# A hand-synchronised, software-pipelined two-layer hypergraph convolution with residual layer norm, written across all five instruction queues

A Trainium2 kernel in raw Bass, reviewed for correctness before it was run.

## The reference

~~~python
import numpy as np
import jax
import jax.numpy as jnp
def _softmax(x, axis=-1):
    return jax.nn.softmax(x, axis=axis)
def _gelu(x):
    return jax.nn.gelu(x, approximate=True)
def _silu(x):
    return jax.nn.silu(x)
def _sigmoid(x):
    return jax.nn.sigmoid(x)
def _layernorm(x, axis=-1, eps=1e-05):
    m = jnp.mean(x, axis=axis, keepdims=True)
    v = jnp.var(x, axis=axis, keepdims=True)
    return (x - m) / jnp.sqrt(v + eps)
def _scatter_add(tgt, idx, src, axis=0):
    return tgt.at[idx].add(src)
def _segment_sum(src, seg, n):
    return jax.ops.segment_sum(src, seg, n)
kernel_name = 'mk_adj_resnorm_d1_adj_r2_140dd7'
def setup_inputs(seed: int=0):
    np.random.seed(seed)
    _w = jnp.asarray
    def _rec_inputs():
        import jax
        import jax.numpy as jnp
        _gk = jax.random.key(seed)
        x = 7.22e-05 + 1 * jax.random.normal(jax.random.fold_in(_gk, 1), (32, 256, 256), jnp.float32)
        _w = (1.0 + jnp.arange(256, dtype=jnp.float32)) ** (-0.5)
        _w = _w / _w.mean()
        _pij = jnp.clip(0.03125 * _w[:, None] * _w[None, :], 0.0, 1.0)
        _a = jax.random.uniform(jax.random.fold_in(_gk, 2), (32, 256, 256)) < _pij
        _a = jnp.logical_or(_a, jnp.swapaxes(_a, -1, -2))
        _a = jnp.logical_or(_a, jnp.eye(256, dtype=bool))
        _af = _a.astype(jnp.float32)
        _af = _af * jax.random.uniform(jax.random.fold_in(_gk, 3), (32, 256, 256), jnp.float32, 0.05, 1)
        adj = _af
        return (x, adj)
    x, adj = _rec_inputs()
    def _L0_gnn_setup():
        import jax, jax.numpy as jnp
        import numpy as np
        EPS_LN = 1e-05
        def hypergraph_conv(x, adj, W, b):
            N, C, _ = adj.shape
            H = (adj != 0).astype(x.dtype)
            w = adj.reshape(N, -1)[:, :C]
            xw = jnp.einsum('ncd,hd->nch', x, W)
            Dn = jnp.einsum('nce,ne->nc', H, w)
            Dn = jnp.where(Dn > 0, 1.0 / Dn, 0.0)
            Be = H.sum(axis=1)
            Be = jnp.where(Be > 0, 1.0 / Be, 0.0)
            m = Be[:, :, None] * jnp.einsum('nce,nch->neh', H, xw)
            out = Dn[:, :, None] * jnp.einsum('nce,neh->nch', H, m)
            return out + b
        def layer_norm(x, g, b):
            mu = jnp.mean(x, axis=-1, keepdims=True)
            var = jnp.var(x, axis=-1, keepdims=True)
            return (x - mu) * jax.lax.rsqrt(var + EPS_LN) * g + b
        key = jax.random.key(seed)
        ks = jax.random.split(key, 4)
        N, C, Din, Dh, Dout = (16, 512, 256, 512, 256)
        x = jax.random.normal(ks[0], (N, C, Din), dtype=jnp.float32)
        adj = jax.random.uniform(ks[1], (N, C, C), dtype=jnp.float32, minval=0.1, maxval=1.0)
        W1 = jax.random.normal(ks[2], (Dh, Din), dtype=jnp.float32) * (1.0 / np.sqrt(Din))
        b1 = jnp.zeros((Dh,), dtype=jnp.float32)
        gamma = jnp.ones((Dh,), dtype=jnp.float32)
        beta = jnp.zeros((Dh,), dtype=jnp.float32)
        W2 = jax.random.normal(ks[3], (Dout, Dh), dtype=jnp.float32) * (1.0 / np.sqrt(Dh))
        b2 = jnp.zeros((Dout,), dtype=jnp.float32)
        return {'x': x, 'adj': adj, 'W1': W1, 'b1': b1, 'gamma': gamma, 'beta': beta, 'W2': W2, 'b2': b2}
    _L0_gnn_all = _L0_gnn_setup()
    _L0_gnn_in = {k: v for k, v in _L0_gnn_all.items() if k in ('W1', 'b1', 'gamma', 'beta', 'W2', 'b2')}
    del _L0_gnn_all
    return {'x': x, 'adj': adj, 'L0_gnn_W1': _L0_gnn_in['W1'], 'L0_gnn_b1': _L0_gnn_in['b1'], 'L0_gnn_gamma': _L0_gnn_in['gamma'], 'L0_gnn_beta': _L0_gnn_in['beta'], 'L0_gnn_W2': _L0_gnn_in['W2'], 'L0_gnn_b2': _L0_gnn_in['b2']}
def reference(x, adj, L0_gnn_W1, L0_gnn_b1, L0_gnn_gamma, L0_gnn_beta, L0_gnn_W2, L0_gnn_b2):
    import jax
    import jax.numpy as jnp
    def _L0_gnn_ref(x, adj, W1, b1, gamma, beta, W2, b2):
        import jax, jax.numpy as jnp
        import numpy as np
        EPS_LN = 1e-05
        def hypergraph_conv(x, adj, W, b):
            N, C, _ = adj.shape
            H = (adj != 0).astype(x.dtype)
            w = adj.reshape(N, -1)[:, :C]
            xw = jnp.einsum('ncd,hd->nch', x, W)
            Dn = jnp.einsum('nce,ne->nc', H, w)
            Dn = jnp.where(Dn > 0, 1.0 / Dn, 0.0)
            Be = H.sum(axis=1)
            Be = jnp.where(Be > 0, 1.0 / Be, 0.0)
            m = Be[:, :, None] * jnp.einsum('nce,nch->neh', H, xw)
            out = Dn[:, :, None] * jnp.einsum('nce,neh->nch', H, m)
            return out + b
        def layer_norm(x, g, b):
            mu = jnp.mean(x, axis=-1, keepdims=True)
            var = jnp.var(x, axis=-1, keepdims=True)
            return (x - mu) * jax.lax.rsqrt(var + EPS_LN) * g + b
        h = jax.nn.relu(hypergraph_conv(x, adj, W1, b1))
        h = layer_norm(h, gamma, beta)
        y = hypergraph_conv(h, adj, W2, b2)
        return y + x
    x = _layernorm(x + _L0_gnn_ref(x, adj, L0_gnn_W1, L0_gnn_b1, L0_gnn_gamma, L0_gnn_beta, L0_gnn_W2, L0_gnn_b2), axis=-1)
    return x
_drawn_inputs = setup_inputs
def setup_inputs(seed=0):
    import zlib
    import numpy as np
    out = dict(_drawn_inputs(seed))
    spreads = {'L0_gnn_b1': (0.0, 0.1),
     'L0_gnn_gamma': (1.0, 0.2),
     'L0_gnn_beta': (0.0, 0.1),
     'L0_gnn_b2': (0.0, 0.1)}
    factors = {}
    for name, (base, spread) in spreads.items():
        noise = np.random.default_rng([zlib.crc32(name.encode()), seed]).standard_normal(out[name].shape)
        drawn = base * np.exp(spread * noise) if base else spread * noise
        out[name] = jnp.asarray(drawn.astype(out[name].dtype))
    for name, factor in factors.items():
        out[name] = (out[name] * factor).astype(out[name].dtype)
    return out
~~~

## The kernel

A first version; none has passed the check yet.

The kernel runs 32 graphs through two hypergraph convolutions, a hidden layer norm and a residual layer norm. Neighbouring graphs overlap: while graph i is in its hidden and projection stages, graph i+1 is loaded, transposed and aggregated, and graph i-1 finishes its second convolution. Each fp32 operand is split into an f32r high part and a low remainder, so the fast matmul format keeps nearly full precision. ScalarE makes the high parts, VectorE and GpSimd make the low parts and statistics, and semaphores alone order the engines around a three-slot ring.

~~~python
import concourse.bass as bass
from concourse import mybir
from contextlib import ExitStack
def hypergraph_kernel(nc, x, adj, w1, b1, gamma, beta, w2, b2, out):
    f32 = mybir.dt.float32
    f32r = mybir.dt.float32r
    ALU = mybir.AluOpType
    ACT = mybir.ActivationFunctionType
    AX = mybir.AxisListType
    P = nc.NUM_PARTITIONS
    N, C, D = x.shape
    DH = w1.shape[0]
    B = C // P
    HB = DH // P
    EPS = 1e-5
    TINY = 1.2e-38
    RING = 3
    LOOPS = (N - 2) // RING
    C_LOADS = 4 + B
    W2T_DONE = 2 * B
    assert (B, HB) == (2, 4) and 1 + RING * LOOPS == N - 1
    x_rows = x.rearrange("n (p b) d -> n p b d", b=B)
    adj_rows = adj.rearrange("n (p b) e -> n p b e", b=B)
    out_rows = out.rearrange("n (p b) d -> n p b d", b=B)
    ctx = ExitStack()
    with ctx:
        def sb(name, shape, dt=f32):
            return ctx.enter_context(nc.sbuf_tensor(name, shape, dt))
        def ps(name, shape):
            return ctx.enter_context(nc.psum_tensor(name, shape, f32))
        def sem(name):
            return ctx.enter_context(nc.semaphore(name))
        ident = sb("ident", [P, P])
        w1_nat = sb("w1_nat", [P, HB, D])
        w2_nat = sb("w2_nat", [P, B, DH])
        w1t_hi = sb("w1t_hi", [P, B, DH], f32r)
        w1t_lo = sb("w1t_lo", [P, B, DH], f32r)
        w2t = sb("w2t", [P, HB, D])
        w2g_hi = sb("w2g_hi", [P, HB, D], f32r)
        w2g_lo = sb("w2g_lo", [P, HB, D], f32r)
        gamma_col = sb("gamma_col", [P, HB])
        beta_col = sb("beta_col", [P, HB])
        beta_wide = sb("beta_wide", [P, HB, P])
        ones = sb("ones", [P, P])
        b1_all = sb("b1_all", [P, DH])
        b2_all = sb("b2_all", [P, B, D])
        bias_rows = sb("bias_rows", [P, D], f32r)
        averager = sb("averager", [P, P], f32r)
        row0_nat = sb("row0_nat", [N, C])
        row0_hi = sb("row0_hi", [P, B, N, 2], f32r)
        minus_half = sb("minus_half", [P, B])
        adj_in = sb("adj_in", [P, RING, B, C])
        x_in = sb("x_in", [P, RING, B, D])
        H = sb("H", [P, RING, B, C], f32r)
        HT = sb("HT", [P, RING, B, C], f32r)
        skip = sb("skip", [P, RING, B, D])
        counts = sb("counts", [P, RING, 2, B])
        recips = sb("recips", [P, RING, 2, B])
        dn = sb("dn", [P, RING, B])
        clamp = sb("clamp", [P, 2, B])
        x_hi = sb("x_hi", [P, B, D], f32r)
        x_lo = sb("x_lo", [P, B, D], f32r)
        m_hi = sb("m_hi", [P, B, D], f32r)
        m_lo = sb("m_lo", [P, B, D], f32r)
        a_hi = sb("a_hi", [P, B, C], f32r)
        a_lo = sb("a_lo", [P, B, C], f32r)
        pre = sb("pre", [P, B, DH])
        act_h = sb("act_h", [P, B, DH])
        norm_h = sb("norm_h", [P, B, DH])
        bn_h = sb("bn_h", [P, B, 6])
        mv_h = sb("mv_h", [P, B, 2])
        var_h = sb("var_h", [P, B])
        rstd_h = sb("rstd_h", [P, B])
        minus_mean_h = sb("minus_mean_h", [P, B])
        t_hi = sb("t_hi", [P, B, HB, P], f32r)
        t_lo = sb("t_lo", [P, B, HB, P], f32r)
        y_hi = sb("y_hi", [P, B, D], f32r)
        y_lo = sb("y_lo", [P, B, D], f32r)
        p_hi = sb("p_hi", [P, B, D], f32r)
        p_lo = sb("p_lo", [P, B, D], f32r)
        res = sb("res", [P, B, D])
        bn_o = sb("bn_o", [P, B, 6])
        mv_o = sb("mv_o", [P, B, 2])
        var_o = sb("var_o", [P, B])
        rstd_o = sb("rstd_o", [P, B])
        minus_mean_o = sb("minus_mean_o", [P, B])
        fin = sb("fin", [P, B, D])
        ht_ps = ps("ht_ps", [P, B, C])
        deg_ps = ps("deg_ps", [P, B, C])
        ma_ps = ps("ma_ps", [P, B, C])
        ypo_ps = ps("ypo_ps", [P, B, D])
        z_ps = ps("z_ps", [P, B, DH])
        t_ps = ps("t_ps", [P, B, HB, P])
        w_in = sem("w_in")
        c_in = sem("c_in")
        setup_pool = sem("setup_pool")
        setup_pe = sem("setup_pe")
        setup_act = sem("setup_act")
        setup_dve = sem("setup_dve")
        row0_steps = sem("row0_steps")
        bias_steps = sem("bias_steps")
        adj_loaded = [sem(f"adj_loaded{r}") for r in range(RING)]
        x_loaded = [sem(f"x_loaded{r}") for r in range(RING)]
        h_made = sem("h_made")
        xhi_made = sem("xhi_made")
        xlo_made = sem("xlo_made")
        skip_half = sem("skip_half")
        skip_made = sem("skip_made")
        ht_turned = sem("ht_turned")
        ht_made = sem("ht_made")
        m_done = sem("m_done")
        deg_done = sem("deg_done")
        deg_summed = sem("deg_summed")
        clamped = sem("clamped")
        recip_made = sem("recip_made")
        dn_made = sem("dn_made")
        mhi_made = sem("mhi_made")
        mlo_made = sem("mlo_made")
        a_done = sem("a_done")
        ahi_made = sem("ahi_made")
        alo_made = sem("alo_made")
        z_done = sem("z_done")
        pre_made = sem("pre_made")
        relu_made = sem("relu_made")
        bnh_made = sem("bnh_made")
        mvh_made = sem("mvh_made")
        rstdh_steps = sem("rstdh_steps")
        norm_made = sem("norm_made")
        t_turned = sem("t_turned")
        thi_made = sem("thi_made")
        tlo_made = sem("tlo_made")
        y_done = sem("y_done")
        yhi_made = sem("yhi_made")
        ylo_made = sem("ylo_made")
        p_done = sem("p_done")
        phi_made = sem("phi_made")
        plo_made = sem("plo_made")
        o_done = sem("o_done")
        res_made = sem("res_made")
        bno_made = sem("bno_made")
        mvo_made = sem("mvo_made")
        rstdo_steps = sem("rstdo_steps")
        fin_made = sem("fin_made")
        stored = sem("stored")
        def read(cut):
            return cut.bitcast(f32)
        block = ctx.enter_context(nc.Block())
        @block.sync
        def _(sp):
            sp.dma_start(w1_nat[:], w1.rearrange("(b p) d -> p b d", p=P)).then_inc(w_in, 16)
            sp.dma_start(w2_nat[:], w2.rearrange("(b p) h -> p b h", p=P)).then_inc(w_in, 16)
            def load(n, r, again):
                if again:
                    sp.wait_ge(h_made, n - RING + 1)
                sp.dma_start(adj_in[:, r], adj_rows[n]).then_inc(adj_loaded[r], 16)
                if again:
                    sp.wait_ge(xhi_made, n - RING + 1)
                    sp.wait_ge(xlo_made, n - RING + 1)
                    sp.wait_ge(skip_made, n - RING + 1)
                sp.dma_start(x_in[:, r], x_rows[n]).then_inc(x_loaded[r], 16)
            def store(n):
                sp.wait_ge(fin_made, 2 * (n + 1))
                sp.dma_start(out_rows[n], fin[:]).then_inc(stored, 16)
            for n in range(RING):
                load(n, n, False)
            with sp.Fori(1, N // RING) as j:
                for c in range(RING):
                    load(RING * j + c, c, True)
                    store(RING * j + c - RING)
            for n in range(RING * (N // RING), N):
                load(n, n % RING, True)
                store(n - RING)
            for n in range(N - RING, N):
                store(n)
            sp.wait_ge(stored, 16 * N)
        @block.gpsimd
        def _(pool):
            pool.memset(ident[:], 0.0).then_inc(setup_pool, 1)
            pool.memset(ones[:], 1.0).then_inc(setup_pool, 1)
            pool.memset(minus_half[:], -0.5).then_inc(setup_pool, 1)
            pool.wait_ge(setup_pool, 3)
            pool.affine_select(out=ident[:], in_=ident[:], compare_op=ALU.not_equal, fill=1.0, base=0,
                               pattern=[[-1, P]], channel_multiplier=1).then_inc(setup_pool, 1)
            pool.wait_ge(c_in, 16 * C_LOADS)
            def cut_x(n, r, arrived):
                pool.wait_ge(x_loaded[r], arrived)
                pool.wait_ge(xhi_made, n + 1)
                pool.wait_ge(m_done, n)
                pool.tensor_tensor(x_lo[:], x_in[:, r], read(x_hi[:]), ALU.subtract).then_inc(xlo_made, 1)
            def add_skip(n, r, reused):
                if reused:
                    pool.wait_ge(res_made, B * (n - 1))
                pool.tensor_tensor(skip[:, r], x_in[:, r], b2_all[:], ALU.add).then_inc(skip_half, 1)
                pool.wait_ge(skip_half, n + 1)
                pool.tensor_tensor(skip[:, r], skip[:, r], x_in[:, r], ALU.add).then_inc(skip_made, 1)
            def normalise_hidden(n, b, reused):
                k = B * n + b
                pool.wait_ge(mvh_made, k + 1)
                pool.wait_ge(setup_pool, 1)
                pool.tensor_scalar(var_h[:, b:b + 1], mv_h[:, b, 1:2], EPS, None, ALU.add).then_inc(rstdh_steps, 1)
                pool.wait_ge(rstdh_steps, 3 * k + 1)
                pool.tensor_tensor(rstd_h[:, b:b + 1], var_h[:, b:b + 1], minus_half[:, 0:1],
                                   ALU.pow).then_inc(rstdh_steps, 1)
                pool.tensor_scalar(minus_mean_h[:, b:b + 1], mv_h[:, b, 0:1], -1.0, None,
                                   ALU.mult).then_inc(rstdh_steps, 1)
                pool.wait_ge(rstdh_steps, 3 * k + 3)
                if reused:
                    pool.wait_ge(t_turned, k - 1)
                pool.wait_ge(setup_pool, 1)
                pool.tensor_scalar(norm_h[:, b], act_h[:, b], minus_mean_h[:, b:b + 1], rstd_h[:, b:b + 1],
                                   ALU.add, ALU.mult).then_inc(norm_made, 1)
            def normalise_out(n):
                pool.wait_ge(mvo_made, B * (n + 1))
                pool.wait_ge(setup_pool, 1)
                pool.tensor_scalar(var_o[:], mv_o[:, :, 1], EPS, None, ALU.add).then_inc(rstdo_steps, 1)
                pool.wait_ge(rstdo_steps, 3 * n + 1)
                pool.tensor_tensor(rstd_o[:], var_o[:], minus_half[:], ALU.pow).then_inc(rstdo_steps, 1)
                pool.tensor_scalar(minus_mean_o[:], mv_o[:, :, 0], -1.0, None, ALU.mult).then_inc(rstdo_steps, 1)
                pool.wait_ge(rstdo_steps, 3 * n + 3)
                pool.wait_ge(stored, 16 * n)
                pool.wait_ge(setup_pool, 1)
                for b in range(B):
                    pool.tensor_scalar(fin[:, b], res[:, b], minus_mean_o[:, b:b + 1], rstd_o[:, b:b + 1],
                                       ALU.add, ALU.mult).then_inc(fin_made, 1)
            def step(j, c, first=False, last=False):
                i = RING * j + c
                if not first:
                    normalise_out(i - 1)
                if not last:
                    cut_x(i + 1, (c + 1) % RING, 16 * (j + (c + 1) // RING + 1))
                add_skip(i, c % RING, not first)
                normalise_hidden(i, 0, not first)
                normalise_hidden(i, 1, not first)
            cut_x(0, 0, 16)
            step(0, 0, first=True)
            with pool.Fori(0, LOOPS) as j:
                for c in range(1, RING + 1):
                    step(j, c)
            step(LOOPS, 1, last=True)
            normalise_out(N - 1)
        @block.scalar
        def _(act):
            act.dma_start(b1_all[:], b1.partition_broadcast(P)).then_inc(c_in, 16)
            for b in range(B):
                act.dma_start(b2_all[:, b], b2.partition_broadcast(P)).then_inc(c_in, 16)
            act.dma_start(gamma_col[:], gamma.rearrange("(b p) -> p b", p=P),
                          allow_slow_non_contiguous=True).then_inc(c_in, 16)
            act.dma_start(beta_col[:], beta.rearrange("(b p) -> p b", p=P),
                          allow_slow_non_contiguous=True).then_inc(c_in, 16)
            act.dma_start(row0_nat[:], adj[:, 0, :]).then_inc(c_in, 16)
            def cut_x(n, r, arrived):
                act.wait_ge(x_loaded[r], arrived)
                act.wait_ge(m_done, n)
                act.activation(x_hi[:], x_in[:, r], ACT.Copy).then_inc(xhi_made, 1)
            def keep_ht(n, r):
                act.wait_ge(ht_turned, n + 1)
                for b in range(B):
                    act.activation(HT[:, r, b], ht_ps[:, b], ACT.Copy,
                                   accum_out=counts[:, r, 0, b:b + 1]).then_inc(ht_made, 1)
            def cut_m(n, r):
                act.wait_ge(m_done, n + 1)
                act.wait_ge(recip_made, n + 1)
                act.wait_ge(a_done, n)
                for b in range(B):
                    act.activation(m_hi[:, b], ma_ps[:, b], ACT.Copy,
                                   scale=recips[:, r, 0, b:b + 1]).then_inc(mhi_made, 1)
            def cut_a(n):
                act.wait_ge(a_done, n + 1)
                act.wait_ge(z_done, B * n)
                act.activation(a_hi[:], ma_ps[:], ACT.Copy).then_inc(ahi_made, 1)
            def relu(n, b, reused):
                act.wait_ge(pre_made, B * n + b + 1)
                if reused:
                    act.wait_ge(norm_made, B * n + b - 1)
                act.activation(act_h[:, b], pre[:, b], ACT.Relu).then_inc(relu_made, 1)
            def cut_t(n, b):
                act.wait_ge(t_turned, B * n + b + 1)
                act.wait_ge(y_done, n)
                act.activation(t_hi[:, b], t_ps[:, b], ACT.Copy).then_inc(thi_made, 1)
            def cut_y(n):
                act.wait_ge(y_done, n + 1)
                act.wait_ge(p_done, n)
                act.activation(y_hi[:], ypo_ps[:], ACT.Copy).then_inc(yhi_made, 1)
            def cut_p(n, r):
                act.wait_ge(p_done, n + 1)
                act.wait_ge(o_done, n)
                for b in range(B):
                    act.activation(p_hi[:, b], ypo_ps[:, b], ACT.Copy,
                                   scale=recips[:, r, 0, b:b + 1]).then_inc(phi_made, 1)
            def step(j, c, first=False, last=False):
                i = RING * j + c
                if not first:
                    cut_y(i - 1)
                if not last:
                    cut_x(i + 1, (c + 1) % RING, 16 * (j + (c + 1) // RING + 1))
                relu(i, 0, not first)
                relu(i, 1, not first)
                if not first:
                    cut_p(i - 1, (c - 1) % RING)
                if not last:
                    keep_ht(i + 1, (c + 1) % RING)
                    cut_m(i + 1, (c + 1) % RING)
                cut_t(i, 0)
                cut_t(i, 1)
                if not last:
                    cut_a(i + 1)
            cut_x(0, 0, 16)
            for b in range(B):
                act.wait_ge(setup_pe, b + 1)
                act.activation(w1t_hi[:, b], z_ps[:, b], ACT.Copy).then_inc(setup_act, 1)
            act.wait_ge(c_in, 16 * C_LOADS)
            act.wait_ge(setup_dve, W2T_DONE)
            for b in range(HB):
                act.activation(w2g_hi[:, b], w2t[:, b], ACT.Copy,
                               scale=gamma_col[:, b:b + 1]).then_inc(setup_act, 1)
            keep_ht(0, 0)
            cut_m(0, 0)
            cut_a(0)
            step(0, 0, first=True)
            with act.Fori(0, LOOPS) as j:
                for c in range(1, RING + 1):
                    step(j, c)
            step(LOOPS, 1, last=True)
            cut_y(N - 1)
            cut_p(N - 1, (N - 1) % RING)
        @block.vector
        def _(dve):
            def make_h(n, r, arrived, reused):
                dve.wait_ge(adj_loaded[r], arrived)
                if reused:
                    dve.wait_ge(p_done, n - RING + 1)
                dve.tensor_scalar(H[:, r], adj_in[:, r], 0.0, None, ALU.not_equal).then_inc(h_made, 1)
            def reciprocals(n, r):
                dve.wait_ge(deg_done, n + 1)
                dve.tensor_reduce(counts[:, r, 1], deg_ps[:, :, 0:2], AX.X, ALU.add).then_inc(deg_summed, 1)
                dve.wait_ge(deg_summed, n + 1)
                dve.wait_ge(ht_made, B * (n + 1))
                dve.tensor_scalar(clamp[:], counts[:, r], TINY, None, ALU.max).then_inc(clamped, 1)
                dve.wait_ge(clamped, n + 1)
                dve.reciprocal(recips[:, r], clamp[:]).then_inc(recip_made, 1)
                dve.wait_ge(recip_made, n + 1)
                dve.scalar_tensor_tensor(out=dn[:, r], in0=counts[:, r, 1], scalar=0.0, in1=recips[:, r, 1],
                                         op0=ALU.is_gt, op1=ALU.mult).then_inc(dn_made, 1)
            def cut_m(n, r):
                for b in range(B):
                    dve.wait_ge(mhi_made, B * n + b + 1)
                    dve.scalar_tensor_tensor(out=m_lo[:, b], in0=ma_ps[:, b], scalar=recips[:, r, 0, b:b + 1],
                                             in1=read(m_hi[:, b]), op0=ALU.mult,
                                             op1=ALU.subtract).then_inc(mlo_made, 1)
            def cut_a(n):
                dve.wait_ge(ahi_made, n + 1)
                dve.tensor_tensor(a_lo[:], ma_ps[:], read(a_hi[:]), ALU.subtract).then_inc(alo_made, 1)
            def scale_z(n, r, b, reused):
                dve.wait_ge(z_done, B * n + b + 1)
                dve.wait_ge(dn_made, n + 1)
                if reused:
                    dve.wait_ge(relu_made, B * n + b - 1)
                dve.scalar_tensor_tensor(out=pre[:, b], in0=z_ps[:, b], scalar=dn[:, r, b:b + 1],
                                         in1=b1_all[:], op0=ALU.mult, op1=ALU.add).then_inc(pre_made, 1)
            def hidden_moments(n, b, reused):
                k = B * n + b + 1
                dve.wait_ge(relu_made, k)
                dve.bn_stats(bn_h[:, b], act_h[:, b]).then_inc(bnh_made, 1)
                dve.wait_ge(bnh_made, k)
                if reused:
                    dve.wait_ge(norm_made, k - B)
                dve.wait_ge(setup_dve, 1)
                dve.bn_aggr(mv_h[:, b], bn_h[:, b]).then_inc(mvh_made, 1)
            def cut_t(n, b):
                dve.wait_ge(thi_made, B * n + b + 1)
                dve.tensor_tensor(t_lo[:, b], t_ps[:, b], read(t_hi[:, b]), ALU.subtract).then_inc(tlo_made, 1)
            def cut_y(n):
                dve.wait_ge(yhi_made, n + 1)
                dve.tensor_tensor(y_lo[:], ypo_ps[:], read(y_hi[:]), ALU.subtract).then_inc(ylo_made, 1)
            def cut_p(n, r):
                for b in range(B):
                    dve.wait_ge(phi_made, B * n + b + 1)
                    dve.scalar_tensor_tensor(out=p_lo[:, b], in0=ypo_ps[:, b], scalar=recips[:, r, 0, b:b + 1],
                                             in1=read(p_hi[:, b]), op0=ALU.mult,
                                             op1=ALU.subtract).then_inc(plo_made, 1)
            def finish(n, r):
                dve.wait_ge(o_done, n + 1)
                dve.wait_ge(skip_made, n + 1)
                dve.wait_ge(fin_made, B * n)
                for b in range(B):
                    dve.scalar_tensor_tensor(out=res[:, b], in0=ypo_ps[:, b], scalar=dn[:, r, b:b + 1],
                                             in1=skip[:, r, b], op0=ALU.mult, op1=ALU.add).then_inc(res_made, 1)
                for b in range(B):
                    dve.wait_ge(res_made, B * n + b + 1)
                    dve.bn_stats(bn_o[:, b], res[:, b]).then_inc(bno_made, 1)
                for b in range(B):
                    dve.wait_ge(bno_made, B * n + b + 1)
                    dve.wait_ge(setup_dve, 1)
                    dve.bn_aggr(mv_o[:, b], bn_o[:, b]).then_inc(mvo_made, 1)
            def step(j, c, first=False, last=False):
                i = RING * j + c
                if not first:
                    cut_y(i - 1)
                if not last:
                    make_h(i + 1, (c + 1) % RING, 16 * (j + (c + 1) // RING + 1), not first)
                scale_z(i, c % RING, 0, not first)
                hidden_moments(i, 0, not first)
                scale_z(i, c % RING, 1, not first)
                hidden_moments(i, 1, not first)
                if not first:
                    cut_p(i - 1, (c - 1) % RING)
                if not last:
                    reciprocals(i + 1, (c + 1) % RING)
                    cut_m(i + 1, (c + 1) % RING)
                cut_t(i, 0)
                cut_t(i, 1)
                if not last:
                    cut_a(i + 1)
                if not first:
                    finish(i - 1, (c - 1) % RING)
            make_h(0, 0, 16, False)
            for b in range(B):
                dve.wait_ge(setup_act, b + 1)
                dve.tensor_tensor(w1t_lo[:, b], z_ps[:, b], read(w1t_hi[:, b]), ALU.subtract).then_inc(setup_dve, 1)
            for b in range(B):
                dve.wait_ge(setup_pe, B + b + 1)
                dve.tensor_copy(w2t[:, :, b * P:(b + 1) * P], t_ps[:, b]).then_inc(setup_dve, 1)
            dve.wait_ge(setup_pe, 2 * B + 1)
            for b in range(B):
                turned = deg_ps[:, b, 0:N]
                dve.tensor_copy(row0_hi[:, b, :, 0], turned).then_inc(row0_steps, 1)
                dve.wait_ge(row0_steps, 2 * b + 1)
                dve.tensor_tensor(row0_hi[:, b, :, 1], turned, read(row0_hi[:, b, :, 0]),
                                  ALU.subtract).then_inc(row0_steps, 1)
            dve.wait_ge(c_in, 16 * C_LOADS)
            dve.wait_ge(setup_pool, 2)
            for b in range(HB):
                dve.tensor_scalar(beta_wide[:, b], ones[:], beta_col[:, b:b + 1], None, ALU.mult).then_inc(setup_dve, 1)
            dve.tensor_scalar(averager[:], ones[:], 2.0 / P, None, ALU.mult).then_inc(setup_dve, 1)
            for b in range(HB):
                dve.wait_ge(setup_act, B + b + 1)
                dve.scalar_tensor_tensor(out=w2g_lo[:, b], in0=w2t[:, b], scalar=gamma_col[:, b:b + 1],
                                         in1=read(w2g_hi[:, b]), op0=ALU.mult,
                                         op1=ALU.subtract).then_inc(setup_dve, 1)
            dve.wait_ge(setup_pe, 2 * B + 2)
            dve.tensor_copy(bias_rows[:], ypo_ps[:, 0]).then_inc(bias_steps, 1)
            dve.wait_ge(bias_steps, 1)
            dve.tensor_tensor(bias_rows[P // 2:P], ypo_ps[P // 2:P, 0], read(bias_rows[P // 2:P]),
                              ALU.subtract).then_inc(bias_steps, 1)
            reciprocals(0, 0)
            cut_m(0, 0)
            cut_a(0)
            step(0, 0, first=True)
            with dve.Fori(0, LOOPS) as j:
                for c in range(1, RING + 1):
                    step(j, c)
            step(LOOPS, 1, last=True)
            cut_y(N - 1)
            cut_p(N - 1, (N - 1) % RING)
            finish(N - 1, (N - 1) % RING)
        @block.tensor
        def _(pe):
            def product(out, pairs, start=True, stop=True):
                for k, (lhs, rhs) in enumerate(pairs):
                    mm = pe.matmul(out, lhs, rhs, start=start and k == 0, stop=stop and k == len(pairs) - 1)
                return mm
            def turn_h(n, r):
                pe.wait_ge(h_made, n + 1)
                pe.wait_ge(ht_made, B * n)
                for e in range(B):
                    for b in range(B):
                        mm = pe.transpose(ht_ps[:, e, b * P:(b + 1) * P], read(H[:, r, b, e * P:(e + 1) * P]),
                                          ident[:])
                mm.then_inc(ht_turned, 1)
            def edge_sums(n, r):
                pe.wait_ge(xhi_made, n + 1)
                pe.wait_ge(alo_made, n)
                for e in range(B):
                    if e == 0:
                        for b in range(B):
                            pe.matmul(ma_ps[:, e], H[:, r, b, e * P:(e + 1) * P], x_hi[:, b], start=(b == 0), stop=False)
                        pe.wait_ge(xlo_made, n + 1)
                        pairs = [(H[:, r, b, 0:P], x_lo[:, b]) for b in range(B)]
                        product(ma_ps[:, e], pairs, start=False)
                    else:
                        mm = product(ma_ps[:, e], [(H[:, r, b, e * P:(e + 1) * P], part[:, b])
                                                   for part in (x_hi, x_lo) for b in range(B)])
                mm.then_inc(m_done, 1)
            def degrees(n, r):
                pe.wait_ge(ht_made, B * (n + 1))
                pe.wait_ge(deg_summed, n)
                for b in range(B):
                    mm = product(deg_ps[:, b, 0:2], [(HT[:, r, e, b * P:(b + 1) * P], row0_hi[:, e, n, :])
                                                     for e in range(B)])
                mm.then_inc(deg_done, 1)
            def node_sums(n, r):
                pe.wait_ge(mhi_made, B * (n + 1))
                pe.wait_ge(mlo_made, B * (n + 1))
                for d in range(B):
                    mm = product(ma_ps[:, d], [(part[:, e, d * P:(d + 1) * P], HT[:, r, e])
                                               for part in (m_hi, m_lo) for e in range(B)])
                mm.then_inc(a_done, 1)
            def hidden(n, reused):
                pe.wait_ge(ahi_made, n + 1)
                pe.wait_ge(alo_made, n + 1)
                for b in range(B):
                    if reused:
                        pe.wait_ge(pre_made, B * n + b - 1)
                    mm = product(z_ps[:, b], [(a[:, d, b * P:(b + 1) * P], w[:, d])
                                              for a, w in ((a_hi, w1t_hi), (a_hi, w1t_lo), (a_lo, w1t_hi))
                                              for d in range(B)])
                    mm.then_inc(z_done, 1)
            def turn_t(n, b, reused):
                pe.wait_ge(norm_made, B * n + b + 1)
                if reused:
                    pe.wait_ge(tlo_made, B * n + b - 1)
                for h in range(HB):
                    mm = pe.transpose(t_ps[:, b, h], norm_h[:, b, h * P:(h + 1) * P], ident[:])
                mm.then_inc(t_turned, 1)
            def project(n):
                pe.wait_ge(res_made, B * n)
                for b in range(B):
                    pe.matmul(ypo_ps[:, b], averager[:], bias_rows[:], start=True, stop=False)
                    pe.wait_ge(thi_made, B * n + b + 1)
                    product(ypo_ps[:, b], [(t_hi[:, b, h], w[:, h]) for w in (w2g_hi, w2g_lo) for h in range(HB)],
                            start=False, stop=False)
                    pe.wait_ge(tlo_made, B * n + b + 1)
                    mm = product(ypo_ps[:, b], [(t_lo[:, b, h], w2g_hi[:, h]) for h in range(HB)], start=False)
                mm.then_inc(y_done, 1)
            def edge_sums_2(n, r):
                pe.wait_ge(yhi_made, n + 1)
                pe.wait_ge(ylo_made, n + 1)
                for e in range(B):
                    mm = product(ypo_ps[:, e], [(H[:, r, b, e * P:(e + 1) * P], part[:, b])
                                                for part in (y_hi, y_lo) for b in range(B)])
                mm.then_inc(p_done, 1)
            def node_sums_2(n, r):
                pe.wait_ge(phi_made, B * (n + 1))
                pe.wait_ge(plo_made, B * (n + 1))
                for b in range(B):
                    mm = product(ypo_ps[:, b], [(HT[:, r, e, b * P:(b + 1) * P], part[:, e])
                                                for part in (p_hi, p_lo) for e in range(B)])
                mm.then_inc(o_done, 1)
            def step(j, c, first=False, last=False):
                i = RING * j + c
                now, after, before = c % RING, (c + 1) % RING, (c - 1) % RING
                hidden(i, not first)
                if not first:
                    edge_sums_2(i - 1, before)
                if not last:
                    turn_h(i + 1, after)
                    edge_sums(i + 1, after)
                    degrees(i + 1, after)
                if not first:
                    node_sums_2(i - 1, before)
                turn_t(i, 0, not first)
                turn_t(i, 1, not first)
                if not last:
                    node_sums(i + 1, after)
                project(i)
            pe.wait_ge(w_in, 32)
            pe.wait_ge(setup_pool, 4)
            for b in range(B):
                for h in range(HB):
                    mm = pe.transpose(z_ps[:, b, h * P:(h + 1) * P], w1_nat[:, h, b * P:(b + 1) * P], ident[:])
                mm.then_inc(setup_pe, 1)
            for b in range(B):
                for h in range(HB):
                    mm = pe.transpose(t_ps[:, b, h], w2_nat[:, b, h * P:(h + 1) * P], ident[:])
                mm.then_inc(setup_pe, 1)
            pe.wait_ge(c_in, 16 * C_LOADS)
            for b in range(B):
                mm = pe.transpose(deg_ps[:, b, 0:N], row0_nat[:, b * P:(b + 1) * P], ident[0:N, 0:N])
            mm.then_inc(setup_pe, 1)
            pe.wait_ge(setup_dve, W2T_DONE + HB + 1)
            mm = product(ypo_ps[:, 0], [(beta_wide[:, h], w2t[:, h]) for h in range(HB)])
            mm.then_inc(setup_pe, 1)
            turn_h(0, 0)
            edge_sums(0, 0)
            pe.wait_ge(row0_steps, 2 * B)
            degrees(0, 0)
            node_sums(0, 0)
            pe.wait_ge(setup_dve, W2T_DONE + 2 * HB + 1)
            pe.wait_ge(bias_steps, 2)
            step(0, 0, first=True)
            with pe.Fori(0, LOOPS) as j:
                for c in range(1, RING + 1):
                    step(j, c)
            step(LOOPS, 1, last=True)
            edge_sums_2(N - 1, (N - 1) % RING)
            node_sums_2(N - 1, (N - 1) % RING)
_INS = ["x", "adj", "L0_gnn_W1", "L0_gnn_b1", "L0_gnn_gamma", "L0_gnn_beta", "L0_gnn_W2", "L0_gnn_b2"]
def kernel(**inputs):
    import numpy as _np
    import concourse.bacc as _bacc
    from concourse import mybir as _mybir
    from concourse.bass_utils import run_bass_kernel_spmd as _run
    nc = _bacc.Bacc("TRN2", target_bir_lowering=False, num_devices=1)
    arrays, args = {}, []
    for name in _INS:
        a = _np.ascontiguousarray(inputs[name])
        arrays[f"in_{name}"] = a
        args.append(nc.dram_tensor(f"in_{name}", a.shape, _mybir.dt.from_np(a.dtype), kind="ExternalInput").ap())
    shape = arrays["in_x"].shape
    out = nc.dram_tensor("out_0", shape, _mybir.dt.float32, kind="ExternalOutput").ap()
    hypergraph_kernel(nc, *args, out)
    r = _run(nc, [arrays], core_ids=[0])
    return r.results[0]["out_0"]
~~~

## The check

The check is the build for the chip, then a run in the instruction-level simulator with its race detector on. The run must end, and the outputs must be finite and agree with the reference within bounds. The ways it can end:

A. it passes
B. a data race: two accesses to the same memory (SBUF, PSUM or DRAM) that nothing orders, a PSUM bank conflict among them
C. a semaphore race: a wait that different increments can meet, or an increment or clear that is not ordered with a wait and can change what the wait sees
D. deadlock or hang: instructions wait on each other for ever, whether the build finds the cycle, the simulator stops, or the run times out
E. NaN or inf turns up in an output or on the way
F. wrong values: finite, but they differ from the reference by more than the check allows
G. a read of memory that was never written or still holds another tile's data, or an access out of bounds
H. the build refuses the kernel: no space, an operand or instruction that the hardware rules do not allow, or a check of the builder such as low-precision accumulation
I. the chip stops the program with an error

## The review, before the run

**Queue order against cross-engine waits (highest risk).** Every compute engine runs a `step` in program order, so each wait must be met by work that does not sit behind that wait. Take i = 1, the first trip of each `Fori`.

- GpSimd begins step 1 with `normalise_out(i - 1)`, which opens with `pool.wait_ge(mvo_made, B * (n + 1))`. With n = 0 it needs `mvo_made` >= 2.
- `mvo_made` is incremented only in VectorE's `finish`. `finish(0)` is the last call of VectorE's step 1, and it starts with `dve.wait_ge(o_done, n + 1)`, so it needs `o_done` >= 1.
- `o_done` comes from `node_sums_2(0)`. In TensorE's step 1 that call stands after `edge_sums(2)`.
- `edge_sums(2)` contains `pe.wait_ge(xlo_made, n + 1)`, so it needs `xlo_made` >= 3.
- GpSimd has made two increments by then: `cut_x(0)` before the steps and `cut_x(1)` in step 0. The third is `cut_x(2)`, which stands in GpSimd's step 1 directly behind `normalise_out(0)`.

The cycle closes: GpSimd `normalise_out(0)` → VectorE `finish(0)` → TensorE `node_sums_2(0)` → TensorE `edge_sums(2)` → GpSimd `cut_x(2)` → GpSimd `normalise_out(0)`. No other line increments `xlo_made`, `o_done` or `mvo_made`, and timing cannot help.

A second cycle exists. VectorE's `cut_t(1, 0)` precedes `finish(0)` and needs `thi_made` >= 3. That needs `turn_t(1, 0)`, whose `norm_made` >= 3 comes from `normalise_hidden(1, 0)`, also behind `normalise_out(0)`. Moving `cut_x` alone would therefore not be enough; `normalise_out(i - 1)` must follow both `normalise_hidden` calls.

**Before that point.** Setup counts agree. `setup_pe` reaches 6, `setup_act` 6 and `setup_dve` 4 + 5 + 4 = 13, matching `W2T_DONE + 2 * HB + 1`. Step 0 skips `normalise_out` and `finish`, so it can complete.

**Ring loads.** `16 * (j + (c + 1) // RING + 1)` equals 16·((i+1)//3 + 1) for c = 0..3. Each slot has its own semaphore, and a refill waits for all its readers (`h_made`, or `xhi_made`, `xlo_made` and `skip_made`). Safe.

**Buffers used again.**
- `H` waits on `p_done`.
- `HT` is ordered by TensorE program order through `ht_turned`.
- `x_hi` and `x_lo` wait on `m_done`.
- `a_hi` waits on `z_done`, and `a_lo` follows through `ahi_made`.
- `pre`, `act_h`, `norm_h` and `t_hi` each wait on the previous graph's reader.
- `skip` waits on `res_made` from `finish(n-2)`, stricter than needed but already issued in the earlier VectorE step.
- `fin` waits on `stored`, with one store in flight.

**PSUM.** The tensors take 1+1+1+1+2+2 = 8 banks exactly. Groups sharing a bank finish before the next `start`, so the clearing of written-bits harms no open sum. `project(n)` waits on `res_made` >= 2n before reusing `ypo_ps`. One doubtful place is `cut_m` and `cut_p`: ScalarE may read block 1 while VectorE reads block 0 of the same bank. The Trainium skill's PSUM page counts read against read as a collision on the chip. This is a smaller chance for B if the detector models it.

**Shapes, memory and numerics.**
- SBUF use is roughly 120 KiB per partition, and 55 semaphores are used.
- The `(p b)` node layout is the same for x, adj and out.
- Degree 0 gives 1/1.2e-38, about 8.3e37, which is finite; `is_gt` then multiplies it to 0 as the reference does.
- The averager of 1/64 over 64 high and 64 low rows yields the beta bias.
- `skip` = 2x + b2 matches the two residual additions.
- No VectorE instruction takes two PSUM tensors.

**Build.** Forms such as `ALU.pow` on GpSimd, or f32r matmuls with two columns, could be refused, but nothing shown forbids them.

The place that deserves the least trust is the position of `normalise_out(i - 1)` at the head of GpSimd's `step`.

Chances: A 2%, B 3%, C 1%, D 86%, E 1%, F 1%, G 1%, H 4%, I 1%.

Forecast: D

## The result

The version failed with a data race.

~~~text
PsumBankConflict: PSUM bank conflict (core 0): DVE READ(ma_ps) and the earlier Activation READ(ma_ps) both use PSUM bank 2, partitions 0-31, and nothing orders them: the earlier instruction is Activation instruction #17 and engine DVE is only synchronized with Activation instructions through #16. Two engines may not access one 2048-byte PSUM bank within the same 32-partition quadrant at the same time, reads included and whether or not their bytes overlap (here partitions 0-127 on Activation and 0-127 on DVE): the bank is one single-ported RAM per partition and the hardware does not arbitrate. On trn2 the NEFF runs to completion and NRT reports TRAINIUM_NC_ERROR_TYPE_PSUM_COLLISION (NRT_EXEC_COMPLETED_WITH_ERR, code 1004), a colliding read can return corrupted data and a colliding Activation or DVE write is mostly dropped; measured for every pairing of a PE write, an Activation read or write and a DVE read or write in one block, clean across quadrants and across banks. Order the two with a semaphore wait, or put them on different banks. (neuron-cc's scheduler fences such pairs, in a pass concourse does not run; Tile serializes the accesses to each PSUM bank.)
Prior Instruction I-499 : ACT Activation out=[dt.float32r@m_hi_set+256:[[512, 128], [1, 256]]] in=[dt.float32@ma_ps_set+256:[[512, 128], [1, 256]], 0, dt.float32@recips_set+1:[[12, 128], [1, 1]], 0] func=ActivationFunctionType.Copy  update:S[mhi_made]++1
Current Instruction I-753 : DVE TensorScalarPtr wait:S[mhi_made]>=1 out=[dt.float32r@m_lo_set:[[512, 128], [1, 256]]] in=[dt.float32@ma_ps_set:[[512, 128], [1, 256]], dt.float32@recips_set:[[12, 128], [1, 1]], dt.float32@m_hi_set:[[512, 128], [1, 256]]] op0=AluOpType.mult reverse0=False op1=AluOpType.subtract reverse1=False apply_transpose=False is_tensor_scalar_addr=False is_scalar_tensor_tensor=True is_tensor_tensor_scan=False negate_second_output=False  update:S[mlo_made]++1
~~~

## The repair

A later version passed the same check. Against the failing version:

~~~diff
--- before.py
+++ after.py
@@ -142,6 +142,8 @@
         rstdo_steps = sem("rstdo_steps")
         fin_made = sem("fin_made")
         stored = sem("stored")
+        def settled(engine, value):
+            return value if isinstance(value, int) else engine.to_reg(value)
         def read(cut):
             return cut.bitcast(f32)
         block = ctx.enter_context(nc.Block())
@@ -195,42 +197,46 @@
                 pool.tensor_tensor(skip[:, r], skip[:, r], x_in[:, r], ALU.add).then_inc(skip_made, 1)
             def normalise_hidden(n, b, reused):
                 k = B * n + b
-                pool.wait_ge(mvh_made, k + 1)
+                made = settled(pool, k + 1)
                 pool.wait_ge(setup_pool, 1)
+                pool.wait_ge(mvh_made, made)
                 pool.tensor_scalar(var_h[:, b:b + 1], mv_h[:, b, 1:2], EPS, None, ALU.add).then_inc(rstdh_steps, 1)
                 pool.wait_ge(rstdh_steps, 3 * k + 1)
                 pool.tensor_tensor(rstd_h[:, b:b + 1], var_h[:, b:b + 1], minus_half[:, 0:1],
                                    ALU.pow).then_inc(rstdh_steps, 1)
                 pool.tensor_scalar(minus_mean_h[:, b:b + 1], mv_h[:, b, 0:1], -1.0, None,
                                    ALU.mult).then_inc(rstdh_steps, 1)
-                pool.wait_ge(rstdh_steps, 3 * k + 3)
+                steps, used = settled(pool, 3 * k + 3), settled(pool, k - 1)
+                pool.wait_ge(setup_pool, 1)
+                pool.wait_ge(rstdh_steps, steps)
                 if reused:
-                    pool.wait_ge(t_turned, k - 1)
-                pool.wait_ge(setup_pool, 1)
+                    pool.wait_ge(t_turned, used)
                 pool.tensor_scalar(norm_h[:, b], act_h[:, b], minus_mean_h[:, b:b + 1], rstd_h[:, b:b + 1],
                                    ALU.add, ALU.mult).then_inc(norm_made, 1)
             def normalise_out(n):
-                pool.wait_ge(mvo_made, B * (n + 1))
+                made = settled(pool, B * (n + 1))
                 pool.wait_ge(setup_pool, 1)
+                pool.wait_ge(mvo_made, made)
                 pool.tensor_scalar(var_o[:], mv_o[:, :, 1], EPS, None, ALU.add).then_inc(rstdo_steps, 1)
                 pool.wait_ge(rstdo_steps, 3 * n + 1)
                 pool.tensor_tensor(rstd_o[:], var_o[:], minus_half[:], ALU.pow).then_inc(rstdo_steps, 1)
                 pool.tensor_scalar(minus_mean_o[:], mv_o[:, :, 0], -1.0, None, ALU.mult).then_inc(rstdo_steps, 1)
-                pool.wait_ge(rstdo_steps, 3 * n + 3)
-                pool.wait_ge(stored, 16 * n)
+                steps, left = settled(pool, 3 * n + 3), settled(pool, 16 * n)
                 pool.wait_ge(setup_pool, 1)
+                pool.wait_ge(rstdo_steps, steps)
+                pool.wait_ge(stored, left)
                 for b in range(B):
                     pool.tensor_scalar(fin[:, b], res[:, b], minus_mean_o[:, b:b + 1], rstd_o[:, b:b + 1],
                                        ALU.add, ALU.mult).then_inc(fin_made, 1)
             def step(j, c, first=False, last=False):
                 i = RING * j + c
-                if not first:
-                    normalise_out(i - 1)
                 if not last:
                     cut_x(i + 1, (c + 1) % RING, 16 * (j + (c + 1) // RING + 1))
                 add_skip(i, c % RING, not first)
                 normalise_hidden(i, 0, not first)
                 normalise_hidden(i, 1, not first)
+                if not first:
+                    normalise_out(i - 1)
             cut_x(0, 0, 16)
             step(0, 0, first=True)
             with pool.Fori(0, LOOPS) as j:
@@ -342,8 +348,8 @@
                 dve.scalar_tensor_tensor(out=dn[:, r], in0=counts[:, r, 1], scalar=0.0, in1=recips[:, r, 1],
                                          op0=ALU.is_gt, op1=ALU.mult).then_inc(dn_made, 1)
             def cut_m(n, r):
-                for b in range(B):
-                    dve.wait_ge(mhi_made, B * n + b + 1)
+                dve.wait_ge(mhi_made, B * (n + 1))
+                for b in range(B):
                     dve.scalar_tensor_tensor(out=m_lo[:, b], in0=ma_ps[:, b], scalar=recips[:, r, 0, b:b + 1],
                                              in1=read(m_hi[:, b]), op0=ALU.mult,
                                              op1=ALU.subtract).then_inc(mlo_made, 1)
@@ -361,10 +367,12 @@
                 k = B * n + b + 1
                 dve.wait_ge(relu_made, k)
                 dve.bn_stats(bn_h[:, b], act_h[:, b]).then_inc(bnh_made, 1)
+                used = settled(dve, k - B)
+                k = settled(dve, k)
+                dve.wait_ge(setup_dve, 1)
                 dve.wait_ge(bnh_made, k)
                 if reused:
-                    dve.wait_ge(norm_made, k - B)
-                dve.wait_ge(setup_dve, 1)
+                    dve.wait_ge(norm_made, used)
                 dve.bn_aggr(mv_h[:, b], bn_h[:, b]).then_inc(mvh_made, 1)
             def cut_t(n, b):
                 dve.wait_ge(thi_made, B * n + b + 1)
@@ -373,8 +381,8 @@
                 dve.wait_ge(yhi_made, n + 1)
                 dve.tensor_tensor(y_lo[:], ypo_ps[:], read(y_hi[:]), ALU.subtract).then_inc(ylo_made, 1)
             def cut_p(n, r):
-                for b in range(B):
-                    dve.wait_ge(phi_made, B * n + b + 1)
+                dve.wait_ge(phi_made, B * (n + 1))
+                for b in range(B):
                     dve.scalar_tensor_tensor(out=p_lo[:, b], in0=ypo_ps[:, b], scalar=recips[:, r, 0, b:b + 1],
                                              in1=read(p_hi[:, b]), op0=ALU.mult,
                                              op1=ALU.subtract).then_inc(plo_made, 1)
@@ -389,8 +397,9 @@
                     dve.wait_ge(res_made, B * n + b + 1)
                     dve.bn_stats(bn_o[:, b], res[:, b]).then_inc(bno_made, 1)
                 for b in range(B):
-                    dve.wait_ge(bno_made, B * n + b + 1)
+                    k = settled(dve, B * n + b + 1)
                     dve.wait_ge(setup_dve, 1)
+                    dve.wait_ge(bno_made, k)
                     dve.bn_aggr(mv_o[:, b], bn_o[:, b]).then_inc(mvo_made, 1)
             def step(j, c, first=False, last=False):
                 i = RING * j + c
~~~

## Which parts matter

Each of these was run through the same check:

- the repair without its part at lines 198 to 209 (from `pool.wait_ge(mvh_made, k + 1)`) of the failing version: passed the check
- the repair without its part at lines 213 to 222 (from `pool.wait_ge(mvo_made, B * (n + 1))`) of the failing version: passed the check
- the repair without its part at lines 227 to 234 (from `if not first:`) of the failing version: deadlocked ("DeadlockException: Deadlock detected! / simulate(): machine quiescent with 19 timeline(s) still parked — deadlock: /   core 0 I-1309: parked on DeviceAcquire { device: Engine { engine: PE, component: WAIT_STAGE }, role: OTHER, parts: DeviceParts { mask: 65535, mode: 0 } }")
- the repair without its part at lines 376 to 394 (from `for b in range(B):`) of the failing version: failed with a data race ("PsumBankConflict: PSUM bank conflict (core 0): DVE READ(ypo_ps) and the earlier Activation READ(ypo_ps) both use PSUM bank 3, partitions 0-31, and nothing orders them: the earlier instruction is Activation instruction #34 and engine DVE is only synchronized with Activation instructions through #33. Two engines may not access one 2048-byte PSUM bank within the same 32-partition quadrant at the same time, reads included and whether or not their bytes overlap (here partitions 0-127 on Activation and 0-127 on DVE): the bank is one single-ported RAM per parti")
- only the part of the repair at lines 145 to 145 (from `def read(cut):`) of the failing version: failed with a data race, as before
- only the part of the repair at lines 227 to 234 (from `if not first:`) of the failing version: failed with a data race, as before

## Why

**The fault.** `ma_ps = ps("ma_ps", [P, B, C])` holds 2 × 256 fp32 values per partition. That is 2048 bytes, exactly one PSUM bank, so blocks `ma_ps[:, 0]` and `ma_ps[:, 1]` share it. ScalarE's `cut_m` reads both blocks, one after the other, and adds 1 to `mhi_made` after each. VectorE's `cut_m` follows per block:

`dve.wait_ge(mhi_made, B * n + b + 1)`

For n = 0, b = 0 the wait value is 1. ScalarE's first activation meets it, and VectorE may then read `ma_ps[:, 0]` while ScalarE's second activation reads `ma_ps[:, 1]`. The data dependency through `m_hi` is correct. What nothing orders is the use of the bank.

**How it matches the message.** The earlier instruction writes `m_hi_set+256` and reads `ma_ps_set+256`, which is b = 1. The VectorE instruction waits `S[mhi_made]>=1` and reads `ma_ps_set` at offset 0, which is b = 0. The value 1 occurs only for n = 0, so this is the prologue call `cut_m(0, 0)`. Counting ScalarE's code gives six DMA starts, one `cut_x`, two `w1t_hi` copies, four `w2g_hi` copies, two in `keep_ht` and two in `cut_m`. The b = 1 activation is therefore #17, and VectorE has waited through #16 only.

**What removes it.** The repair moves the wait out of VectorE's loop as `dve.wait_ge(mhi_made, B * (n + 1))`. Both ScalarE reads are then complete before VectorE touches the bank. ScalarE's next read of `ma_ps`, in `cut_a`, waits on `a_done`. That follows TensorE's wait on `mlo_made`, so the order holds in the other direction too. This is a real cure.

`cut_p` has the same fault on `ypo_ps`, also one bank. The repair without lines 376 to 394 failed on `ypo_ps`, bank 3, with Activation instruction #34. Counting on from #17, #34 is the b = 1 activation of `cut_p(0)` in the first trip of ScalarE's `Fori`. That part also reorders the `bno_made` wait; the message concerns only the `cut_p` reads.

**A second, later fault.** Without lines 227 to 234 the repair deadlocked. GpSimd's `step` placed `normalise_out(i - 1)` first, ahead of `cut_x(i + 1)` and both `normalise_hidden` calls. At i = 1 it waits for `mvo_made`, which VectorE raises in `finish(0)`, last in its step. `finish(0)` waits for `o_done` from TensorE's `node_sums_2(0)`. That stands behind `edge_sums(2)`, which waits for the `xlo_made` increment of GpSimd's `cut_x(2)`, still behind `normalise_out(0)`. Moving `normalise_out` to the end of the step breaks the cycle. Moving it alone still gave the data race as before, since the prologue comes first.

**What is unrelated.** The `settled` helper alone left the failure as before. Of the reordered waits at lines 198 to 209 and at 213 to 222, neither part is needed by itself: the check passed with either one left out. Leaving out both at once is not run.

**Not settled.** The `cut_m` change and the `hidden_moments` reorder were not run apart, and no run drops them from the repair. The smallest set the evidence points to is the two hoisted waits plus the move of `normalise_out`; that set by itself is not run. The printed deadlock text names only a parked TensorE instruction, so the semaphore cycle comes from the code.

## On a chip

It would do harm if the two reads overlap: the Trainium skill's PSUM page reports that a ScalarE read with a VectorE read of one bank and quadrant raised `PSUM_COLLISION` on every execute measured, disjoint columns included, and that colliding readers mostly get wrong data. Here VectorE is released just as ScalarE begins its second block, so overlap is likely, though this kernel was not run on a chip. By the code, the queue cycle at i = 1 would also stop it there.

## The review in hindsight

The review named the cause and chose another letter. It wrote "ScalarE may read block 1 while VectorE reads block 0 of the same bank", for both `cut_m` and `cut_p`, and cited the rule that makes it a collision. It then left this as "a smaller chance for B if the detector models it" and gave it 3%. The check as stated has its race detector on, and case B expressly includes a PSUM bank conflict.

The other slip was order in time. The review placed its deadlock in step 1 and wrote "Step 0 skips `normalise_out` and `finish`, so it can complete." It did not test the prologue, which runs before step 0, against its own bank remark. `cut_m(0, 0)` is called there on both engines, and the wait value 1 for b = 0 leaves ScalarE's b = 1 read unordered.

The deadlock it derived is real: the repair without lines 227 to 234 deadlocked. It was a later fault.

## What to carry to other kernels

Order PSUM accesses by bank, not by block: when two blocks of one tensor share a 2048-byte bank and its quadrants, a per-block handshake between ScalarE and VectorE can leave their reads unordered even though every data dependency is met. Check read against read, let the second engine wait for the last access of the first, and check the order back to the first engine's next access as well. When a kernel has several faults, place each on the timeline from the prologue onward; the one the run reaches first is likely the one reported, and curing it can expose a deadlock behind it.
